# A change to a kernel

A Trainium2 kernel in raw Bass. Each change is traced through the code before it is run; then its result is given, and at the end why.

## The inputs

From the reference program:

~~~python
kernel_name = 'mk_adaln_d1_jaxref_r8_c0a7a7'
~~~

The reference program's inputs, by name, type and shape:

~~~text
L0_attn_qkv: float32 [4, 512, 256]
L0_attn_in_proj: float32 [768, 256]
L0_attn_in_proj_bias: float32 [768]
L0_attn_out_w: float32 [256, 256]
L0_attn_out_b: float32 [256]
L0_attn_alibi_slopes: float32 [16]
L0_ffn_gate_w: float32 [8, 256]
L0_ffn_w1: float32 [704, 256]
L0_ffn_w3: float32 [704, 256]
L0_ffn_w2: float32 [256, 704]
L0_ffn_a1: float32 [8, 16, 256]
L0_ffn_b1: float32 [8, 704, 16]
L0_ffn_a3: float32 [8, 16, 256]
L0_ffn_b3: float32 [8, 704, 16]
L0_ffn_a2: float32 [8, 16, 704]
L0_ffn_b2: float32 [8, 256, 16]
L0_c: float32 [4, 256]
L0_wmod: float32 [256, 1536]
~~~

## The kernel

This version passes the check below. Parts that the changes do not touch are left out, as marked.

~~~python
from contextlib import ExitStack
import concourse.bass as bass
from concourse import mybir
P = 128
ALU = mybir.AluOpType
ACT = mybir.ActivationFunctionType
BF16 = mybir.dt.bfloat16
F32 = mybir.dt.float32
U32 = mybir.dt.uint32
LN_EPS = 1e-5
GATE_FLOOR = 0.25
PROB_FLOOR = 1e-10
LORA_SCALE = 2.0
MASKED = -3e38
LN_SLOPE = 0.6931471805599453 / 2 ** 23
LN_AT_ZERO = (127 - 0.043) * 0.6931471805599453
def adaln_block(nc, x, wqkvT, bqk, bv, woT, bo, slopes, gateT, w13T, w2T, a13T, b13T, a2T, b2T, cT, wmod,
                consts, pos_rows, out):
    B, S, D = x.shape
    H = slopes.shape[0]
    DH = D // H
    F = w2T.shape[0]
    E = gateT.shape[1]
    KT = D // P
    NB = S // P
    G = 4
    NG = H // G
    NF = F // P
    FT = F - NF * P
    NFT = NF + 1
    NQK = 2 * KT
    SCALE = float(DH) ** -0.5
    assert (B, S, D, H, F, E) == (4, 512, 256, 16, 704, 8) and FT == 64 and b13T.shape[0] == P
    R_SLOPE = 6 * DH
    R_POS = R_SLOPE + 3
    R_NORM = R_SLOPE + 6
    R_ALL = R_SLOPE + 9
    Q_PART = (0, 0, 1, 0, 1, 2)
    K_PART = (0, 1, 0, 2, 1, 0)
    WIDTH1, WIDTH2 = (128, 256, 384, 512), (512, 384, 256, 128)
    START2 = (0, 512, 1024, 896)
    COLS = 1280
    def pair_units(kind, p):
        h = 2 * p
        if kind == "p1":
            return [[(h, 3, 0)], [(h, 2, 0), (h, 0, 384)], [(h + 1, 3, 0)], [(h + 1, 2, 0), (h + 1, 0, 384)], [(h, 1, 0), (h + 1, 1, 256)]]
        return [[(h, 2, 0), (h + 1, 2, 256)], [(h, 0, 0)], [(h, 1, 0), (h, 3, 384)], [(h + 1, 0, 0)], [(h + 1, 1, 0), (h + 1, 3, 384)]]
    PAIRS, LEAD = H // 2, 4
    UNITS = 5
    units = []
    for p in range(PAIRS + LEAD):
        p2 = [("p2", (p - LEAD) * UNITS + i, u) for i, u in enumerate(pair_units("p2", p - LEAD))] if p >= LEAD else []
# ... lines 53 to 57 left out
    place = {(kind, i): n for n, (kind, i, _) in enumerate(units)}
    NS = 2 * NFT
    HS = S // 2
    def attention_steps(engine, alone):
        late = {"act": {"p1": 2.1 if alone else 1.1, "p2": 0.4}, "dve": {"p1": 0.5}}.get(engine, {})
        steps = []
        for n, (kind, i, parts) in enumerate(units):
            if engine in ("pe", "act") or kind == "p1":
                steps.append((n + late.get(kind, 0), kind, (n, i, parts)))
        for p in range(PAIRS):
            end1, end2 = place["p1", UNITS * p + 4], place["p2", UNITS * p + 4]
            if engine == "dve":
                steps.append((place["p2", UNITS * p + 2] + FLOOR_LATE, "floor", 2 * p))
                steps.append((end2 + FLOOR_LATE, "floor", 2 * p + 1))
            if p % 2:
                g = p // 2
                if engine in ("act", "dve"):
                    steps.append((end1 + (1.3 if engine == "act" else 1.2) + (1.0 if alone else 0), "norm", g))
                steps.append((end1 + {"pe": NORM_LATE, "act": NORM_LATE + 0.6, "sp": NORM_LATE + 0.7, "dve": 2.7}[engine], "norm_t", g))
                if engine == "pe":
                    steps += [(end2 + SUM_LATE + 0.3 * j, "pv", (g, j)) for j in range(NB)]
                else:
                    steps.append((end2 + SUM_LATE + 1.8, "pv", g))
        steps.append((len(units) + 5, "y", 0))
        return steps
    def ffn_steps(engine, alone):
        steps = []
        own = engine == "pe"
        for n in range(NS):
            if alone:
                base, second, down = 2.0 * n, 2.0 * (n + 1) + 0.1, 2.0 * (n + 2) + 0.6
                pace = 0.08
            else:
                base = FIRST_BASE[n] if n < len(FIRST_BASE) else FIRST_BASE[-1] + STEP * (n - len(FIRST_BASE) + 1)
                second, down = base + 5.1, base + STEP + 3.1
                pace = 1.0
            if own:
                steps += [(base, "base", (n, 0)), (base + pace, "base", (n, 1)), (base + 2 * pace, "first", n), (second, "second", n),
                          (down, "down_t", n), (down + pace, "down_o", n)]
            else:
                steps += [(base + 2 * pace + 0.5, "first", n), (second + 0.5, "second", n)]
            if n % NFT == NFT - 1:
                steps.append((down + (0.5 if alone else 1.3), "weigh", n // NFT))
                steps.append((down + (0.7 if alone else 2.3), "result", n // NFT))
        return steps
    FLOOR_LATE, SUM_LATE, NORM_LATE = 2.6, 3.9, 4.8
    FIRST_BASE, STEP = (-9, -6, 1.1), 8.2
    def merged(engine, attention, ffn):
        return sorted((attention_steps(engine, not ffn) if attention else []) + (ffn_steps(engine, not attention) if ffn else []),
                      key=lambda step: step[0])
    def ring(ffn):
        return (0, 1, 2) if ffn else (0, 1, 2, 4, 5, 6, 7)
    with ExitStack() as ctx:
        def sb(name, shape, dt=F32):
            return ctx.enter_context(nc.sbuf_tensor(name, shape, dt))
        ps = ctx.enter_context(nc.psum_tensor("ps", [P, 8, 512], F32))
        ATT_BANK, FFN_BANK, T_BANK, OUT_BANK = 3, 4, 6, 7
        scratch = nc.dram_tensor("qk_scratch", (NQK * P, 3, S), BF16, kind="Internal").ap()
        const = sb("const", [P, 896])
# ... lines 117 to 127 left out
        c_t, c_silu = sb("c_t", [P, KT, B]), sb("c_silu", [P, KT, B])
        mod_t = sb("mod_t", [P, 4, KT, B])
        gates = sb("gates", [P, B, 2, D])
        slope, slope_r = sb("slope", [H, 1]), sb("slope_r", [H, 2])
        slope_p = sb("slope_p", [H, 3], BF16)
        xs = sb("xs", [P, B * NB, D])
        stats = sb("stats", [P, (B - 1) * NB, 6])
        mv1, rstd1 = sb("mv1", [P, B * NB, 2]), sb("rstd1", [P, B * NB])
# ... lines 136 to 141 left out
        QA, KA = sb("QA", [P, H, S], BF16), sb("KA", [P, H, S], BF16)
# ... lines 143 to 148 left out
        NPROB = 6
# ... lines 150 to 162 left out
        route = sb("route", [P, 11 * S])
        pickT = route[:, 0:4 * S].rearrange("p (k n) -> p k n", k=4)
        pickw = route[:, 4 * S:7 * S].rearrange("p (k n) -> p k n", k=3)
        um = route[:, 7 * S:11 * S].rearrange("p (k n) -> p k n", k=4)
        wmod_s = route[:, 0:KT * 6 * D].rearrange("p (k n) -> p k n", k=KT)
        c_wide = route[:, 3072:3072 + KT * B * P].rearrange("p (k b n) -> p k b n", k=KT, b=B)
        g_abs, g_sgn = route[:, 4096:4608], route[:, 4608:5120]
        sil, gw, tm = sb("sil", [P, 2, HS]), sb("gw", [P, 2, HS]), sb("tm", [P, 2, HS])
        act1, act2, gsum = sb("act1", [P, 2, HS]), sb("act2", [P, 2, HS]), sb("gsum", [P, 2, HS])
        per = dict(
# ... lines 173 to 186 left out
            blocks = NB if first == "ln1a" else (B - 1) * NB
            per.update({f"{first}_stat": blocks, f"{first}_aggr": blocks, f"{first}_veps": 1, f"{first}_bits": 1, f"{first}_log": 1,
                        f"{first}_seed": 1, f"{first}_poly": 8})
        once = """const_in x_in c_in wmod_in wqkv_in small_in rows_in out_w_in zero_done ffn_in cs_ready cwide_ready
            mod_ps mod_evac modt_ready gate_ps gate_abs gate_sgn gate_neg gate_floor gates_ready sl_1 sl_2 sl_3 sl_4 sl_5
            slope_wide bq_scaled const_ready""".split()
        s = {n: ctx.enter_context(nc.semaphore(n)) for n in [*per, *once]}
        block = ctx.enter_context(nc.Block())
        def wait(eng, name, b, k):
            eng.wait_ge(s[name], b * per[name] + k)
        def wait_apart(eng, name, b, k):
            value = b * per[name] + k
            if not isinstance(b, int):
                value = eng.to_reg(value)
            eng.wait_ge(s["const_ready"], 2)
            eng.wait_ge(s[name], value)
        def tile_cols(f):
            return (f * 2 * P, P) if f < NF else (NF * 2 * P, FT)
        def of_step(n):
            f, half = n % NFT, n // NFT
            return f, slice(half * HS, (half + 1) * HS), FFN_BANK + n % 2, n % 2, P if f < NF else FT
        @block.sync
        def _(sp):
            def load(dst, src, name):
                sp.dma_start(dst, src).then_inc(s[name], 16)
            xv = x.rearrange("b (i p) d -> p (b i) d", p=P)
            load(xs[:, 0:NB, :], xv[:, 0:NB, :], "x_in")
            load(c_t[:], cT.rearrange("(k p) b -> p k b", p=P), "c_in")
            load(const[:], consts, "const_in")
            load(wqkv[:], wqkvT.rearrange("(k p) n -> p k n", p=P), "wqkv_in")
            load(b_qk[:], bqk, "small_in")
            load(b_v[:], bv.rearrange("(o d) -> o d", o=1).to_broadcast([P, D]), "small_in")
            load(b_o[:], bo.rearrange("(o d) -> o d", o=1).to_broadcast([P, D]), "small_in")
            load(slope[:], slopes.rearrange("(h o) -> h o", o=1), "small_in")
            load(gate_w[:], gateT.rearrange("(k p) e -> p k e", p=P), "small_in")
            for i in range(3):
                load(QA[R_POS + i:R_POS + i + 1, :, :], pos_rows[0], "rows_in")
                load(KA[R_SLOPE + i:R_SLOPE + i + 1, :, :], pos_rows[0], "rows_in")
                load(KA[R_NORM + i:R_NORM + i + 1, :, :], pos_rows[1], "rows_in")
            load(xs[:, NB:, :], xv[:, NB:, :], "x_in")
            sp.wait_ge(s["slope_wide"], 6)
            for i in range(3):
                load(QA[R_SLOPE + i:R_SLOPE + i + 1, :, :], slope_w[:, i, :], "rows_in")
                load(KA[R_POS + i:R_POS + i + 1, :, :], slope_w[:, 3 + i, :], "rows_in")
            def regroup(b):
                for side, name in ((0, "q_out"), (1, "k_out")):
                    wait(sp, "qk_parts", b, (side + 1) * KT)
                    sp.dma_start(scratch[side * D:(side + 1) * D].rearrange("(t p) c q -> p t c q", p=P),
                                 qk_p[:, side * KT:(side + 1) * KT, :, :]).then_inc(s[name], 16)
                for side, name, dst, parts in ((0, "q_out", QA, Q_PART), (1, "k_out", KA, K_PART)):
                    wait(sp, name, b, 16)
                    src = scratch[side * D:(side + 1) * D].rearrange("(h d) c q -> d h c q", d=DH)
                    for r, part in enumerate(parts):
                        sp.dma_start(dst[r * DH:(r + 1) * DH, :, :], src[:, :, part, :]).then_inc(s["rows_landed"], 16)
            def run(ba, bf):
                for _, kind, n in merged("sp", ba is not None, bf is not None):
                    if kind == "norm_t":
                        wait(sp, "lse_evac", ba, n + 1)
                        for i in range(3):
                            sp.dma_start(QA[R_NORM + i:R_NORM + i + 1, n * G:(n + 1) * G, :],
                                         lse_t[i * G * NB:(i + 1) * G * NB, :]).then_inc(s["lse_landed"], 16)
                    elif kind == "result":
                        for i in (2 * n, 2 * n + 1):
                            wait(sp, "o_ready", bf, i + 1)
                            sp.dma_start(out[bf, i * P:(i + 1) * P, :], xs[:, bf * NB + i, :]).then_inc(s["store_done"], 16)
            regroup(0)
            run(0, None)
            with sp.Fori(0, B - 1) as b:
                regroup(b + 1)
                run(b + 1, b)
            run(None, B - 1)
            sp.wait_ge(s["store_done"], B * per["store_done"])
        @block.gpsimd
        def _(pool):
            def load(dst, src, name):
                pool.dma_start(dst, src).then_inc(s[name], 16)
            load(wmod_s, wmod.rearrange("(k p) n -> p k n", p=P), "wmod_in")
            nc.gpsimd.memset(V[:], 0.0).then_inc(s["zero_done"], 1)
            nc.gpsimd.memset(wo[:], 0.0).then_inc(s["zero_done"], 1)
            nc.gpsimd.memset(w2[:], 0.0).then_inc(s["zero_done"], 1)
            nc.gpsimd.memset(a2[:], 0.0).then_inc(s["zero_done"], 1)
            nc.gpsimd.memset(floor_c[:], PROB_FLOOR).then_inc(s["zero_done"], 1)
            nc.gpsimd.memset(half_c[:], 0.5).then_inc(s["zero_done"], 1)
            pool.wait_ge(s["zero_done"], 4)
            wov = woT.rearrange("(g c d) n -> c d g n", c=G, d=DH)
            for c in range(G):
                load(wo[32 * c:32 * c + DH, :, :], wov[c], "out_w_in")
            load(w13[:], w13T.rearrange("(k p) n -> p k n", p=P), "ffn_in")
            load(b13[:], b13T, "ffn_in")
            load(a13[:], a13T.rearrange("(k p) n -> p k n", p=P), "ffn_in")
            load(w2[:, 0:NF, :], w2T[0:NF * P].rearrange("(f p) n -> p f n", p=P), "ffn_in")
            load(w2[0:FT, NF, :], w2T[NF * P:F], "ffn_in")
            load(a2[:, 0:NF, :], a2T[0:NF * P].rearrange("(f p) n -> p f n", p=P), "ffn_in")
            load(a2[0:FT, NF, :], a2T[NF * P:F], "ffn_in")
            load(b2[:], b2T, "ffn_in")
            def front(b):
                wait(pool, "v_ready", b, NB)
                nc.gpsimd.tensor_tensor(Vsuf[:, 1], V[:, 2], V[:, 3], ALU.add).then_inc(s["vsuf_mid"], 1)
                wait(pool, "vsuf_mid", b, 1)
                nc.gpsimd.tensor_tensor(Vsuf[:, 0], V[:, 1], Vsuf[:, 1], ALU.add).then_inc(s["vsuf_ready"], 1)
            def bias_of_y(b):
                nc.gpsimd.tensor_tensor(gbias, gates[:, b, 0, :], b_o[:], ALU.mult).then_inc(s["gbias_ready"], 1)
                wait(pool, "gbias_ready", b, 1)
                for i in range(NB):
                    nc.gpsimd.tensor_tensor(xs[:, b * NB + i, :], xs[:, b * NB + i, :], gbias, ALU.add).then_inc(s["x_biased"], 1)
            def routing(b):
                wait(pool, "pickT_ready", b, 2)
                nc.gpsimd.tensor_tensor(pickw[:, 2, :], pickT[:, 1, :], pickT[:, 0, :], ALU.subtract).then_inc(s["pickd_ready"], 1)
                wait(pool, "pickT_ready", b, 4)
                for k in range(2):
                    nc.gpsimd.tensor_tensor(pickw[:, k, :], pickT[:, k, :], pickT[:, 2 + k, :], ALU.mult).then_inc(s["pickw_ready"], 1)
            def ffn(b):
                routing(b)
                for n in range(NS):
                    f, cols, _, turn, m = of_step(n)
                    wait(pool, "fa_act", b, n + 1)
                    if n >= 1:
                        wait(pool, "gsum_ready", b, n)
                    nc.gpsimd.tensor_tensor(gw[0:m, 0, :], act1[0:m, turn, :], pickT[0:m, 2, cols], ALU.mult).then_inc(s["gw_ready"], 1)
                    wait(pool, "fb_act", b, n + 1)
                    nc.gpsimd.tensor_tensor(gw[0:m, 1, :], act2[0:m, turn, :], pickT[0:m, 3, cols], ALU.mult).then_inc(s["gw_ready"], 1)
                    wait(pool, "gw_ready", b, 2 * n + 2)
                    nc.gpsimd.tensor_tensor(gsum[0:m, turn, :], gw[0:m, 0, :], gw[0:m, 1, :], ALU.add).then_inc(s["gsum_ready"], 1)
            front(0)
            pool.wait_ge(s["gates_ready"], B)
            bias_of_y(0)
            with pool.Fori(0, B - 1) as b:
                front(b + 1)
                bias_of_y(b + 1)
                ffn(b)
            ffn(B - 1)
        @block.scalar
        def _(act):
            def seed(tag, b, cols):
                wait(act, f"{tag}_log", b, 1)
                nc.scalar.activation(rstd0[:, 0:cols], logv[:, 0:cols], ACT.Exp, scale=-0.5).then_inc(s[f"{tag}_seed"], 1)
            def modulate(b, n, dst, bank):
                wait(act, f"mod{n}_now", b, 1)
                for k in range(KT):
                    wait(act, f"h{n}T_ps", b, k + 1)
                    nc.scalar.activation(dst[:, k, :], ps[:, bank + k, :], ACT.Identity, scale=modc[:, n - 1, 1, k:k + 1],
                                         bias=modc[:, n - 1, 0, k:k + 1]).then_inc(s[f"h{n}T_ready"], 1)
            def evacuate_qk(b, t):
                wait(act, "qk_ps", b, t + 1)
                if t >= 2:
                    wait(act, "qk_res", b, t - 1)
                nc.scalar.activation(qk_f[:, t % 2, :], ps[:, (t + 2) % 4, :], ACT.Identity, bias=b_qk[:, t:t + 1],
                                     scale=SCALE if t < KT else 1.0).then_inc(s["qk_evac"], 1)
            def routing(b):
                wait(act, "rdiff_ready", b, 1)
                nc.scalar.activation(rexp[:], rdiff[:], ACT.Exp).then_inc(s["rexp_ready"], 1)
                for k in range(3):
                    bank = (5, 3, 5)[k]
                    wait(act, "pick_ps", b, k + 1)
                    nc.scalar.copy(pickT[:, k, :], ps[:, bank, :]).then_inc(s["pickT_ready"], 1)
                nc.scalar.activation(pickT[:, 3, :], ps[:, 5, :], ACT.Identity, scale=-1.0, bias=half_c[:]).then_inc(s["pickT_ready"], 1)
            def run(ba, bf):
                banks = ring(bf is not None)
                for _, kind, n in merged("act", ba is not None, bf is not None):
                    if kind == "p1":
                        at, i, parts = n
                        wait(act, "p1_max", ba, i + 1)
                        for h, blk, c in parts:
                            scores = ps[:, banks[at % len(banks)], c:c + WIDTH1[blk]]
                            last = nc.scalar.activation(scores, scores, ACT.Exp, scale=-1.0, bias=shift[:, h, blk:blk + 1],
                                                        accum_out=zsum[:, h, blk:blk + 1])
                        last.then_inc(s["p1_done"], 1)
                    elif kind == "norm":
                        wait(act, "log_ready", ba, n + 1)
                        nc.scalar.activation(zinv[:], logz[:], ACT.Exp, scale=-1.0).then_inc(s["zinv_ready"], 1)
                    elif kind == "norm_t":
                        wait(act, "lse_ps", ba, n + 1)
                        if n >= 1:
                            wait(act, "lse_landed", ba, 48 * n)
                        nc.scalar.copy(lse_t[:], ps[:, ATT_BANK, :].bitcast(BF16)[0:3 * G * NB, 0:P]).then_inc(s["lse_evac"], 1)
                    elif kind == "p2":
                        at, i, parts = n
                        p, u = i // UNITS, i % UNITS
                        slot = 2 * p % NPROB
                        wait(act, "p2_ps", ba, i + 1)
                        if 2 * p >= NPROB:
                            wait(act, "pv_ps", ba, (2 * p - NPROB) // G + 1)
                        if u:
                            v = u - 1
                            nc.scalar.activation(prob[:, slot + v // 2, (v % 2) * 512:(v % 2 + 1) * 512], ps[:, banks[at % len(banks)], :],
                                                 ACT.Exp).then_inc(s["p2_exp"], 1)
                        else:
                            nc.scalar.activation(prob[:, slot:slot + 2, 1024:1280], ps[:, banks[at % len(banks)], :].rearrange("p (h n) -> p h n", h=2),
                                                 ACT.Exp).then_inc(s["p2_exp"], 1)
                    elif kind == "pv":
                        wait(act, "pv_ps", ba, n + 1)
                        nc.scalar.copy(att[:, n, :], ps[:, ATT_BANK, :]).then_inc(s["att_ready"], 1)
                    elif kind in ("first", "second"):
                        f, cols, bank, turn, m = of_step(n)
                        slot, x_ = (0, "fa") if kind == "first" else (1, "fb")
                        wait(act, x_ + "_ps", bf, n + 1)
                        if n >= 1:
                            wait(act, x_ + "_act", bf, n)
                        nc.scalar.activation(sil[0:m, slot, :], ps[0:m, bank, 0:HS], ACT.Tanh, scale=0.5).then_inc(s[x_ + "_tanh"], 1)
            act.wait_ge(s["c_in"], 16)
            nc.scalar.activation(c_silu[:], c_t[:], ACT.Silu).then_inc(s["cs_ready"], 1)
            seed("ln1a", 0, NB)
            modulate(0, 1, hT, 0)
            for t in range(NQK):
                evacuate_qk(0, t)
            seed("ln1b", 0, (B - 1) * NB)
            run(0, None)
            with act.Fori(0, B - 1) as b:
                modulate(b + 1, 1, hT, 0)
# ... lines 396 to 406 left out
        def _(dve):
            def row_stats(tag, b, first, count, mv, rstd):
                v, bits, lg, r0, a, e = [t_[:, 0:count] for t_ in (veps, vbits, logv, rstd0, ra, re)]
                for i in range(count):
                    nc.vector.bn_stats(stats[:, i, :], xs[:, first + i, :]).then_inc(s[f"{tag}_stat"], 1)
                for i in range(count):
                    wait_apart(dve, f"{tag}_stat", b, i + 1)
                    nc.vector.bn_aggr(mv[:, i, :], stats[:, i, :]).then_inc(s[f"{tag}_aggr"], 1)
                wait(dve, f"{tag}_aggr", b, count)
                nc.vector.tensor_scalar(v, mv[:, :, 1], LN_EPS, None, ALU.add).then_inc(s[f"{tag}_veps"], 1)
                wait(dve, f"{tag}_veps", b, 1)
                nc.vector.tensor_copy(bits, v.bitcast(U32)).then_inc(s[f"{tag}_bits"], 1)
                wait(dve, f"{tag}_bits", b, 1)
                nc.vector.tensor_scalar(lg, bits, LN_SLOPE, -LN_AT_ZERO, ALU.mult, ALU.add).then_inc(s[f"{tag}_log"], 1)
                poly = f"{tag}_poly"
                wait(dve, f"{tag}_seed", b, 1)
                nc.vector.tensor_tensor(a, r0, r0, ALU.mult).then_inc(s[poly], 1)
                wait(dve, poly, b, 1)
                nc.vector.tensor_tensor(a, a, v, ALU.mult).then_inc(s[poly], 1)
                wait(dve, poly, b, 2)
                nc.vector.tensor_scalar(e, a, -1.0, 1.0, ALU.mult, ALU.add).then_inc(s[poly], 1)
                wait(dve, poly, b, 3)
                nc.vector.tensor_scalar(a, e, 35 / 128, 5 / 16, ALU.mult, ALU.add).then_inc(s[poly], 1)
                wait(dve, poly, b, 4)
                nc.vector.tensor_tensor(a, a, e, ALU.mult).then_inc(s[poly], 1)
                wait(dve, poly, b, 5)
                nc.vector.scalar_tensor_tensor(out=a, in0=a, scalar=3 / 8, in1=e, op0=ALU.add, op1=ALU.mult).then_inc(s[poly], 1)
                wait(dve, poly, b, 6)
                nc.vector.scalar_tensor_tensor(out=a, in0=a, scalar=1 / 2, in1=e, op0=ALU.add, op1=ALU.mult).then_inc(s[poly], 1)
                wait(dve, poly, b, 7)
                nc.vector.scalar_tensor_tensor(out=rstd[:, 0:count], in0=a, scalar=1.0, in1=r0, op0=ALU.add, op1=ALU.mult).then_inc(s[poly], 1)
                wait(dve, poly, b, 8)
            def normalise(b, n, xhat, mv, rstd):
                for i in range(NB):
                    nc.vector.tensor_scalar(xhat[:, i, :], xs[:, b * NB + i, :], mv[:, i, 0:1], rstd[:, i:i + 1],
                                            ALU.subtract, ALU.mult).then_inc(s[f"ln{n}_xhat"], 1)
            def mod_of(b, n):
                nc.vector.tensor_copy(modc[:, n - 1].rearrange("p a k -> p (a k)"),
                                      mod_t[:, 2 * n - 2:2 * n].rearrange("p a k b -> p (a k) b")[:, :, b]).then_inc(s[f"mod{n}_now"], 1)
            def split_qk(b, t):
                wait(dve, "qk_evac", b, t + 1)
                nc.vector.tensor_copy(qk_p[:, t, 0, :], qk_f[:, t % 2, :]).then_inc(s["qk_hi"], 1)
                wait(dve, "qk_hi", b, t + 1)
                nc.vector.tensor_tensor(qk_r, qk_f[:, t % 2, :], qk_p[:, t, 0, :], ALU.subtract).then_inc(s["qk_res"], 1)
                wait(dve, "qk_res", b, t + 1)
                nc.vector.tensor_copy(qk_p[:, t, 1, :], qk_r).then_inc(s["qk_mid"], 1)
                wait(dve, "qk_mid", b, t + 1)
                nc.vector.tensor_tensor(qk_p[:, t, 2, :], qk_r, qk_p[:, t, 1, :], ALU.subtract).then_inc(s["qk_parts"], 1)
            def evacuate_v(b):
                for i in range(NB):
                    wait(dve, "v_ps", b, i // 2 * 2 + 2)
                    nc.vector.tensor_tensor(V[:, i, :, 0:DH], ps[:, 2 + i // 2, (i % 2) * D:(i % 2 + 1) * D].rearrange("p (h d) -> p h d", h=H),
                                            b_v[:].rearrange("p (h d) -> p h d", h=H), ALU.add).then_inc(s["v_ready"], 1)
# ... lines 460 to 491 left out
            def run(ba, bf):
                banks = ring(bf is not None)
                for _, kind, n in merged("dve", ba is not None, bf is not None):
# ... lines 495 to 511 left out
                    elif kind == "norm_t":
# ... lines 513 to 523 left out
                        wait(dve, "log_poly", ba, 6 * n + 5)
                        nc.vector.scalar_tensor_tensor(out=za[:], in0=za[:], scalar=1.0, in1=ze[:], op0=ALU.add, op1=ALU.mult).then_inc(s["log_poly"], 1)
                        wait(dve, "log_poly", ba, 6 * n + 6)
                        nc.vector.tensor_tensor(lse[:], lse[:], za[:], ALU.subtract).then_inc(s["lse_ready"], 1)
# ... lines 528 to 535 left out
                    elif kind == "floor":
                        slot = n % NPROB
                        wait(dve, "p2_exp", ba, UNITS * (n // 2) + 3 + 2 * (n % 2))
                        nc.vector.tensor_scalar(prob[:, slot, :], prob[:, slot, :], PROB_FLOOR, None, ALU.max).then_inc(s["p2_ready"], 1)
                    elif kind == "y":
                        wait(dve, "x_biased", ba, NB)
                        for t in range(NB // 2):
                            wait(dve, "y_ps", ba, 2 * t + 2)
# ... lines 544 to 548 left out
                            for i in (2 * t, 2 * t + 1):
                                wait(dve, "y_gated", ba, i + 1)
                                nc.vector.tensor_tensor(xs[:, ba * NB + i, :], xs[:, ba * NB + i, :], ysb[:, i % 2, :],
                                                        ALU.add).then_inc(s["x1_ready"], 1)
                    elif kind in ("first", "second"):
                        f, cols, bank, turn, m = of_step(n)
# ... lines 555 to 586 left out
            nc.vector.tensor_copy(slope_p[:, 0:1], slope[:]).then_inc(s["sl_1"], 1)
            dve.wait_ge(s["sl_1"], 1)
            nc.vector.tensor_tensor(slope_r[:, 0:1], slope[:], slope_p[:, 0:1], ALU.subtract).then_inc(s["sl_2"], 1)
            dve.wait_ge(s["sl_2"], 1)
            nc.vector.tensor_copy(slope_p[:, 1:2], slope_r[:, 0:1]).then_inc(s["sl_3"], 1)
            dve.wait_ge(s["sl_3"], 1)
            nc.vector.tensor_tensor(slope_p[:, 2:3], slope_r[:, 0:1], slope_p[:, 1:2], ALU.subtract).then_inc(s["sl_4"], 1)
            dve.wait_ge(s["sl_4"], 1)
            dve.wait_ge(s["const_in"], 16)
            for i in range(3):
                for sign in (1.0, -1.0):
                    nc.vector.tensor_scalar(slope_w[:, i if sign > 0 else 3 + i, :], slope_p[:, i:i + 1].to_broadcast([H, S]),
                                            sign, None, ALU.mult).then_inc(s["slope_wide"], 1)
            nc.vector.tensor_scalar(b_qk[:, 0:KT], b_qk[:, 0:KT], SCALE, None, ALU.mult).then_inc(s["bq_scaled"], 1)
            nc.vector.tensor_copy(ident_b[:], ident).then_inc(s["const_ready"], 1)
            nc.vector.tensor_copy(kmask_b[:], kmask).then_inc(s["const_ready"], 1)
            dve.wait_ge(s["x_in"], 32)
            dve.wait_ge(s["zero_done"], 6)
            dve.wait_ge(s["const_ready"], 2)
            dve.wait_ge(s["bq_scaled"], 1)
            row_stats("ln1a", 0, 0, NB, mv1[:, 0:NB], rstd1[:, 0:NB])
            normalise(0, 1, xhat1, mv1, rstd1)
            dve.wait_ge(s["cs_ready"], 1)
            nc.vector.tensor_copy(c_wide, c_silu[:].rearrange("p k (b o) -> p k b o", o=1).to_broadcast([P, KT, B, P])).then_inc(s["cwide_ready"], 1)
            dve.wait_ge(s["mod_ps"], 1)
            mods = ps[:, 4, 0:4 * KT * B].rearrange("p (a k b) -> p a k b", a=4, k=KT)
            for a in range(4):
                nc.vector.tensor_scalar(mod_t[:, a], mods[:, a], float(a % 2), None, ALU.add).then_inc(s["modt_ready"], 1)
            dve.wait_ge(s["modt_ready"], 4)
            mod_of(0, 1)
            for t in range(NQK):
                split_qk(0, t)
            evacuate_v(0)
            for b in range(B):
                dve.wait_ge(s["gate_ps"], b + 1)
                if b:
                    dve.wait_ge(s["gates_ready"], b)
                g = ps[:, 6 + b % 2, :]
                nc.vector.tensor_scalar(g_abs, g, -1.0, None, ALU.mult).then_inc(s["gate_neg"], 1)
                dve.wait_ge(s["gate_neg"], b + 1)
                nc.vector.tensor_tensor(g_abs, g, g_abs, ALU.max).then_inc(s["gate_abs"], 1)
                nc.vector.tensor_scalar(g_sgn, g, 0.0, 2.0, ALU.is_ge, ALU.mult).then_inc(s["gate_sgn"], 1)
                dve.wait_ge(s["gate_sgn"], b + 1)
                nc.vector.tensor_scalar(g_abs, g_abs, GATE_FLOOR, None, ALU.max).then_inc(s["gate_floor"], 1)
                dve.wait_ge(s["gate_floor"], b + 1)
                nc.vector.scalar_tensor_tensor(out=gates[:, b].rearrange("p a d -> p (a d)"), in0=g_sgn, scalar=-1.0, in1=g_abs,
                                               op0=ALU.add, op1=ALU.mult).then_inc(s["gates_ready"], 1)
            row_stats("ln1b", 0, NB, (B - 1) * NB, mv1[:, NB:], rstd1[:, NB:])
            dve.wait_ge(s["gates_ready"], B)
            run(0, None)
            with dve.Fori(0, B - 1) as b:
                nc.vector.tensor_copy(mv_now[:], mv1[:, bass.ds((b + 1) * NB, NB), 0:1]).then_inc(s["ln1_now"], 1)
                nc.vector.tensor_copy(rstd_now[:], rstd1[:, bass.ds((b + 1) * NB, NB)]).then_inc(s["ln1_now"], 1)
                mod_of(b + 1, 1)
                wait(dve, "ln1_now", b, 2)
# ... lines 642 to 657 left out
        def _(pe):
            mm = nc.tensor.matmul
            def transposes(b, n, xhat, bank):
                for k in range(KT):
                    for i in range(NB):
                        wait(pe, f"ln{n}_xhat", b, i + 1)
                        last = nc.tensor.transpose(ps[:, bank + k, i * P:(i + 1) * P], xhat[:, i, k * P:(k + 1) * P], ident)
                    last.then_inc(s[f"h{n}T_ps"], 1)
            def front(b):
                transposes(b, 1, xhat1, 0)
                wait(pe, "h1T_ready", b, KT)
                for t in range(NQK):
                    for k in range(KT):
                        last = mm(ps[:, (t + 2) % 4, :], wqkv[:, k, t * P:(t + 1) * P], hT[:, k, :], start=k == 0, stop=k == KT - 1)
                    last.then_inc(s["qk_ps"], 1)
                wait(pe, "qk_evac", b, 2)
                for i in range(NB):
                    for k in range(KT):
                        last = mm(ps[:, 2 + i // 2, (i % 2) * D:(i % 2 + 1) * D], hT[:, k, i * P:(i + 1) * P],
                                  wqkv[:, k, 2 * D:3 * D], start=k == 0, stop=k == KT - 1)
                    last.then_inc(s["v_ps"], 1)
            def targets(n):
                f, _, bank, _, _ = of_step(n)
                c0, _ = tile_cols(f)
                return [(ps[:, bank, 0:HS], c0), (ps[:, bank, HS:2 * HS], c0 + P)][:2 if f < NF else 1]
            def base(b, n, j):
                f, cols, bank, _, _ = of_step(n)
                if n == 1 and j == 0:
                    wait(pe, "pickT_ready", b, 4)
                if n >= 2 and j == 0:
                    wait(pe, "fb_act", b, n - 1)
                if j < len(targets(n)):
                    dst, c0 = targets(n)[j]
                    for k in range(KT):
                        mm(dst, w13[:, k, c0:c0 + P], h2T[:, k, cols], start=j == 0 and k == 0, stop=True, skip_group_check=True)
# ... lines 693 to 727 left out
            def run(ba, bf):
                banks = ring(bf is not None)
                norms, sums = 0, 0
                for _, kind, n in merged("pe", ba is not None, bf is not None):
                    if kind in ("p1", "p2"):
# ... lines 733 to 737 left out
                        if at >= len(banks):
                            was, j, _ = units[at - len(banks)]
                            wait(pe, "p1_done" if was == "p1" else "p2_exp", ba, j + 1)
                    if kind == "p1":
                        for h, blk, c in parts:
# ... lines 743 to 745 left out
                    elif kind == "p2":
                        if i % (2 * UNITS) == 0:
                            wait(pe, "lse_landed", ba, 48 * (i // (2 * UNITS) + 1))
                        for h, blk, c in parts:
                            mm(ps[:, banks[at % len(banks)], c:c + P], ident_b[:], kmask_b[:], start=True, stop=True)
                            last = mm(ps[:, banks[at % len(banks)], c:c + WIDTH2[blk]], KA[0:R_ALL, h, blk * P:(blk + 1) * P], QA[0:R_ALL, h, blk * P:S],
                                      start=False, stop=True, skip_group_check=True)
                        last.then_inc(s["p2_ps"], 1)
                    elif kind == "norm_t":
                        wait_apart(pe, "lse_parts", ba, n + 1)
                        if norms:
                            wait(pe, "lse_evac", ba, norms)
# ... lines 758 to 784 left out
                        if part == NB - 1:
                            last.then_inc(s["pv_ps"], 1)
                    elif kind == "y":
                        wait(pe, "att_ready", ba, NG)
                        wait(pe, "p2_exp", ba, UNITS * PAIRS)
                        for i in range(NB):
                            for g in range(NG):
# ... lines 792 to 816 left out
                    elif kind == "result":
                        wait(pe, "tm_ready", bf, n + 1)
                        for i in range(2):
                            mm(ps[:, OUT_BANK, i * D:(i + 1) * D], tm[:, 0, i * P:(i + 1) * P], b2[:], start=False, stop=True,
                               skip_group_check=True).then_inc(s["o_ps"], 1)
            pe.wait_ge(s["const_ready"], 2)
            pe.wait_ge(s["wmod_in"], 16)
            pe.wait_ge(s["cs_ready"], 1)
            for a, chunk in enumerate((0, 1, 3, 4)):
                for t in range(KT):
                    for k in range(KT):
                        last = mm(ps[:, 4, (a * KT + t) * B:(a * KT + t + 1) * B], wmod_s[:, k, chunk * D + t * P:chunk * D + (t + 1) * P],
                                  c_silu[:, k, :], start=k == 0, stop=k == KT - 1)
            last.then_inc(s["mod_ps"], 1)
            pe.wait_ge(s["wqkv_in"], 16)
            front(0)
            pe.wait_ge(s["cwide_ready"], 1)
            for b in range(B):
                if b >= 2:
                    pe.wait_ge(s["gates_ready"], b - 1)
                for n, chunk in enumerate((2, 5)):
                    for k in range(KT):
                        last = mm(ps[:, 6 + b % 2, n * D:(n + 1) * D], c_wide[:, k, b, :], wmod_s[:, k, chunk * D:(chunk + 1) * D],
                                  start=k == 0, stop=k == KT - 1)
                last.then_inc(s["gate_ps"], 1)
            pe.wait_ge(s["rows_in"], 16 * 15)
            pe.wait_ge(s["out_w_in"], 64)
            pe.wait_ge(s["ffn_in"], 128)
            pe.wait_ge(s["small_in"], 80)
            pe.wait_ge(s["gates_ready"], B)
            run(0, None)
            with pe.Fori(0, B - 1) as b:
                wait(pe, "y_gated", b, NB)
                front(b + 1)
# ... lines 851 to 855 left out
_OUT = (4, 512, 256)
def kernel(L0_attn_qkv, L0_attn_in_proj, L0_attn_in_proj_bias, L0_attn_out_w, L0_attn_out_b, L0_attn_alibi_slopes, L0_ffn_gate_w,
# ... lines 858 to 866 left out
    E, R, D = a["a1"].shape
    F = a["w1"].shape[0]
    def pair(u, v):
        cuts = list(range(0, F, 128))
        return np.concatenate([m[:, n:n + 128] for n in cuts for m in (u, v)], axis=1)
    def ranks(w):
        return w.transpose(0, 2, 1).reshape(E * R, w.shape[1])
# ... lines 874 to 888 left out
    for name, v in arrays.items():
        v = np.ascontiguousarray(v)
        feed[f"in_{name}"] = v
        args.append(nc.dram_tensor(f"in_{name}", v.shape, mybir.dt.from_np(v.dtype), kind="ExternalInput").ap())
    args.append(nc.dram_tensor("result", _OUT, F32, kind="ExternalOutput").ap())
# ... lines 894 to 896 left out
~~~

## The check

Each version is built for the chip and then run in the instruction-level simulator with its race detector on. The run must end, and the outputs must be finite and agree with the reference within bounds. A version can fail by a data race, a semaphore race, a deadlock, NaN or inf, wrong values, a read of memory that it has not written, or a refusal by the build. The simulator fills memory that was never written with NaN and refuses most reads of bytes that still belong to an earlier tile. The race detector takes semaphore waits and drains, with what follows from them, as order. Queue order serves between TensorE's matmuls and transposes, except in the row-tile case below; on another engine it does not order a compute instruction's write after an earlier compute instruction's read, whatever the distance. It also counts as data races, when nothing orders them, two engines on one PSUM bank and 32-partition quadrant, reads included; two matmuls from different row tiles of one tiling mode into one bank and quadrant; and two Pool instructions in which different Q7 cores both read or both write the same 16 partitions, the cores being counted from each operand's start partition. A wait on an engine's compute instruction covers its earlier compute instructions. Most reads of SBUF or PSUM bytes last written under another tensor's name are refused, padding included.

## Change 1, to the kernel above

~~~diff
--- before.py
+++ after.py
@@ -60,24 +60,28 @@
     HS = S // 2
     def attention_steps(engine, alone):
         late = {"act": {"p1": 2.1 if alone else 1.1, "p2": 0.4}, "dve": {"p1": 0.5}}.get(engine, {})
+        floor_late, sum_late, norm_late = (3.6, 5.9, 8.2) if alone else (2.6, 3.9, 4.8)
         steps = []
+        if alone and engine in ("pe", "act", "dve"):
+            steps += [(5.3, "gates", 0)] if engine != "dve" else []
+            steps += [] if engine == "pe" else [(len(units) + (2.1 if engine == "act" else 1.9), "statistics", 0)]
         for n, (kind, i, parts) in enumerate(units):
             if engine in ("pe", "act") or kind == "p1":
                 steps.append((n + late.get(kind, 0), kind, (n, i, parts)))
         for p in range(PAIRS):
             end1, end2 = place["p1", UNITS * p + 4], place["p2", UNITS * p + 4]
             if engine == "dve":
-                steps.append((place["p2", UNITS * p + 2] + FLOOR_LATE, "floor", 2 * p))
-                steps.append((end2 + FLOOR_LATE, "floor", 2 * p + 1))
+                steps.append((place["p2", UNITS * p + 2] + floor_late, "floor", 2 * p))
+                steps.append((end2 + floor_late, "floor", 2 * p + 1))
             if p % 2:
                 g = p // 2
                 if engine in ("act", "dve"):
                     steps.append((end1 + (1.3 if engine == "act" else 1.2) + (1.0 if alone else 0), "norm", g))
-                steps.append((end1 + {"pe": NORM_LATE, "act": NORM_LATE + 0.6, "sp": NORM_LATE + 0.7, "dve": 2.7}[engine], "norm_t", g))
+                steps.append((end1 + {"pe": norm_late, "act": norm_late + 0.6, "sp": norm_late + 0.7, "dve": 2.7}[engine], "norm_t", g))
                 if engine == "pe":
-                    steps += [(end2 + SUM_LATE + 0.3 * j, "pv", (g, j)) for j in range(NB)]
+                    steps += [(end2 + sum_late + 0.3 * j, "pv", (g, j)) for j in range(NB)]
                 else:
-                    steps.append((end2 + SUM_LATE + 1.8, "pv", g))
+                    steps.append((end2 + sum_late + 1.8, "pv", g))
         steps.append((len(units) + 5, "y", 0))
         return steps
     def ffn_steps(engine, alone):
@@ -100,13 +104,12 @@
                 steps.append((down + (0.5 if alone else 1.3), "weigh", n // NFT))
                 steps.append((down + (0.7 if alone else 2.3), "result", n // NFT))
         return steps
-    FLOOR_LATE, SUM_LATE, NORM_LATE = 2.6, 3.9, 4.8
     FIRST_BASE, STEP = (-9, -6, 1.1), 8.2
     def merged(engine, attention, ffn):
         return sorted((attention_steps(engine, not ffn) if attention else []) + (ffn_steps(engine, not attention) if ffn else []),
                       key=lambda step: step[0])
     def ring(ffn):
-        return (0, 1, 2) if ffn else (0, 1, 2, 4, 5, 6, 7)
+        return (0, 1, 2) if ffn else (0, 1, 2, 4, 5)
     with ExitStack() as ctx:
         def sb(name, shape, dt=F32):
             return ctx.enter_context(nc.sbuf_tensor(name, shape, dt))
@@ -165,8 +168,8 @@
         pickw = route[:, 4 * S:7 * S].rearrange("p (k n) -> p k n", k=3)
         um = route[:, 7 * S:11 * S].rearrange("p (k n) -> p k n", k=4)
         wmod_s = route[:, 0:KT * 6 * D].rearrange("p (k n) -> p k n", k=KT)
-        c_wide = route[:, 3072:3072 + KT * B * P].rearrange("p (k b n) -> p k b n", k=KT, b=B)
-        g_abs, g_sgn = route[:, 4096:4608], route[:, 4608:5120]
+        select = route[0:B, 3072:3072 + B * P].rearrange("p (b n) -> p b n", b=B)
+        g_abs, g_sgn, g_all = [route[0:B, c:c + 2 * D] for c in (3584, 4096, 4608)]
         sil, gw, tm = sb("sil", [P, 2, HS]), sb("gw", [P, 2, HS]), sb("tm", [P, 2, HS])
         act1, act2, gsum = sb("act1", [P, 2, HS]), sb("act2", [P, 2, HS]), sb("gsum", [P, 2, HS])
         per = dict(
@@ -187,8 +190,8 @@
             blocks = NB if first == "ln1a" else (B - 1) * NB
             per.update({f"{first}_stat": blocks, f"{first}_aggr": blocks, f"{first}_veps": 1, f"{first}_bits": 1, f"{first}_log": 1,
                         f"{first}_seed": 1, f"{first}_poly": 8})
-        once = """const_in x_in c_in wmod_in wqkv_in small_in rows_in out_w_in zero_done ffn_in cs_ready cwide_ready
-            mod_ps mod_evac modt_ready gate_ps gate_abs gate_sgn gate_neg gate_floor gates_ready sl_1 sl_2 sl_3 sl_4 sl_5
+        once = """const_in x_in x_rest_in c_in wmod_in wmod_rest_in wqkv_in small_in rows_in out_w_in zero_done ffn_in cs_ready select_ready
+            mod_ps mod_evac modt_ready gate_ps gate_abs gate_sgn gate_neg gate_floor gate_rows gate_wide gates_ready sl_1 sl_2 sl_3 sl_4 sl_5
             slope_wide bq_scaled const_ready""".split()
         s = {n: ctx.enter_context(nc.semaphore(n)) for n in [*per, *once]}
         block = ctx.enter_context(nc.Block())
@@ -223,7 +226,7 @@
                 load(QA[R_POS + i:R_POS + i + 1, :, :], pos_rows[0], "rows_in")
                 load(KA[R_SLOPE + i:R_SLOPE + i + 1, :, :], pos_rows[0], "rows_in")
                 load(KA[R_NORM + i:R_NORM + i + 1, :, :], pos_rows[1], "rows_in")
-            load(xs[:, NB:, :], xv[:, NB:, :], "x_in")
+            load(xs[:, NB:, :], xv[:, NB:, :], "x_rest_in")
             sp.wait_ge(s["slope_wide"], 6)
             for i in range(3):
                 load(QA[R_SLOPE + i:R_SLOPE + i + 1, :, :], slope_w[:, i, :], "rows_in")
@@ -260,7 +263,8 @@
         def _(pool):
             def load(dst, src, name):
                 pool.dma_start(dst, src).then_inc(s[name], 16)
-            load(wmod_s, wmod.rearrange("(k p) n -> p k n", p=P), "wmod_in")
+            wmod_v = wmod.rearrange("(k p) n -> p k n", p=P)
+            load(wmod_s[:, :, 0:2 * D], wmod_v[:, :, 0:2 * D], "wmod_in")
             nc.gpsimd.memset(V[:], 0.0).then_inc(s["zero_done"], 1)
             nc.gpsimd.memset(wo[:], 0.0).then_inc(s["zero_done"], 1)
             nc.gpsimd.memset(w2[:], 0.0).then_inc(s["zero_done"], 1)
@@ -269,6 +273,7 @@
             nc.gpsimd.memset(half_c[:], 0.5).then_inc(s["zero_done"], 1)
             pool.wait_ge(s["zero_done"], 4)
             wov = woT.rearrange("(g c d) n -> c d g n", c=G, d=DH)
+            load(wmod_s[:, :, 2 * D:], wmod_v[:, :, 2 * D:], "wmod_rest_in")
             for c in range(G):
                 load(wo[32 * c:32 * c + DH, :, :], wov[c], "out_w_in")
             load(w13[:], w13T.rearrange("(k p) n -> p k n", p=P), "ffn_in")
@@ -351,6 +356,12 @@
                             last = nc.scalar.activation(scores, scores, ACT.Exp, scale=-1.0, bias=shift[:, h, blk:blk + 1],
                                                         accum_out=zsum[:, h, blk:blk + 1])
                         last.then_inc(s["p1_done"], 1)
+                    elif kind == "gates":
+                        for b in range(B):
+                            act.wait_ge(s["gate_wide"], b + 1)
+                            nc.scalar.copy(gates[:, b].rearrange("p a d -> p (a d)"), ps[:, 6 + b % 2, :]).then_inc(s["gates_ready"], 1)
+                    elif kind == "statistics":
+                        seed("ln1b", 0, (B - 1) * NB)
                     elif kind == "norm":
                         wait(act, "log_ready", ba, n + 1)
                         nc.scalar.activation(zinv[:], logz[:], ACT.Exp, scale=-1.0).then_inc(s["zinv_ready"], 1)
@@ -389,7 +400,6 @@
             modulate(0, 1, hT, 0)
             for t in range(NQK):
                 evacuate_qk(0, t)
-            seed("ln1b", 0, (B - 1) * NB)
             run(0, None)
             with act.Fori(0, B - 1) as b:
                 modulate(b + 1, 1, hT, 0)
@@ -537,6 +547,9 @@
                         slot = n % NPROB
                         wait(dve, "p2_exp", ba, UNITS * (n // 2) + 3 + 2 * (n % 2))
                         nc.vector.tensor_scalar(prob[:, slot, :], prob[:, slot, :], PROB_FLOOR, None, ALU.max).then_inc(s["p2_ready"], 1)
+                    elif kind == "statistics":
+                        dve.wait_ge(s["x_rest_in"], 16)
+                        row_stats("ln1b", 0, NB, (B - 1) * NB, mv1[:, NB:], rstd1[:, NB:])
                     elif kind == "y":
                         wait(dve, "x_biased", ba, NB)
                         for t in range(NB // 2):
@@ -600,39 +613,36 @@
             nc.vector.tensor_scalar(b_qk[:, 0:KT], b_qk[:, 0:KT], SCALE, None, ALU.mult).then_inc(s["bq_scaled"], 1)
             nc.vector.tensor_copy(ident_b[:], ident).then_inc(s["const_ready"], 1)
             nc.vector.tensor_copy(kmask_b[:], kmask).then_inc(s["const_ready"], 1)
-            dve.wait_ge(s["x_in"], 32)
+            nc.vector.tensor_copy(select, const[0:B, 0:B].rearrange("p (b o) -> p b o", o=1).to_broadcast([B, B, P])).then_inc(s["select_ready"], 1)
+            dve.wait_ge(s["x_in"], 16)
             dve.wait_ge(s["zero_done"], 6)
             dve.wait_ge(s["const_ready"], 2)
             dve.wait_ge(s["bq_scaled"], 1)
             row_stats("ln1a", 0, 0, NB, mv1[:, 0:NB], rstd1[:, 0:NB])
             normalise(0, 1, xhat1, mv1, rstd1)
-            dve.wait_ge(s["cs_ready"], 1)
-            nc.vector.tensor_copy(c_wide, c_silu[:].rearrange("p k (b o) -> p k b o", o=1).to_broadcast([P, KT, B, P])).then_inc(s["cwide_ready"], 1)
-            dve.wait_ge(s["mod_ps"], 1)
             mods = ps[:, 4, 0:4 * KT * B].rearrange("p (a k b) -> p a k b", a=4, k=KT)
-            for a in range(4):
+            for a in range(2):
+                dve.wait_ge(s["mod_ps"], 1)
                 nc.vector.tensor_scalar(mod_t[:, a], mods[:, a], float(a % 2), None, ALU.add).then_inc(s["modt_ready"], 1)
-            dve.wait_ge(s["modt_ready"], 4)
+            dve.wait_ge(s["modt_ready"], 2)
             mod_of(0, 1)
             for t in range(NQK):
                 split_qk(0, t)
             evacuate_v(0)
-            for b in range(B):
-                dve.wait_ge(s["gate_ps"], b + 1)
-                if b:
-                    dve.wait_ge(s["gates_ready"], b)
-                g = ps[:, 6 + b % 2, :]
-                nc.vector.tensor_scalar(g_abs, g, -1.0, None, ALU.mult).then_inc(s["gate_neg"], 1)
-                dve.wait_ge(s["gate_neg"], b + 1)
-                nc.vector.tensor_tensor(g_abs, g, g_abs, ALU.max).then_inc(s["gate_abs"], 1)
-                nc.vector.tensor_scalar(g_sgn, g, 0.0, 2.0, ALU.is_ge, ALU.mult).then_inc(s["gate_sgn"], 1)
-                dve.wait_ge(s["gate_sgn"], b + 1)
-                nc.vector.tensor_scalar(g_abs, g_abs, GATE_FLOOR, None, ALU.max).then_inc(s["gate_floor"], 1)
-                dve.wait_ge(s["gate_floor"], b + 1)
-                nc.vector.scalar_tensor_tensor(out=gates[:, b].rearrange("p a d -> p (a d)"), in0=g_sgn, scalar=-1.0, in1=g_abs,
-                                               op0=ALU.add, op1=ALU.mult).then_inc(s["gates_ready"], 1)
-            row_stats("ln1b", 0, NB, (B - 1) * NB, mv1[:, NB:], rstd1[:, NB:])
-            dve.wait_ge(s["gates_ready"], B)
+            for a in (2, 3):
+                dve.wait_ge(s["mod_ps"], 2)
+                nc.vector.tensor_scalar(mod_t[:, a], mods[:, a], float(a % 2), None, ALU.add).then_inc(s["modt_ready"], 1)
+            dve.wait_ge(s["gate_ps"], 1)
+            g = ps[0:B, 5, :]
+            nc.vector.tensor_scalar(g_abs, g, -1.0, None, ALU.mult).then_inc(s["gate_neg"], 1)
+            dve.wait_ge(s["gate_neg"], 1)
+            nc.vector.tensor_tensor(g_abs, g, g_abs, ALU.max).then_inc(s["gate_abs"], 1)
+            nc.vector.tensor_scalar(g_sgn, g, 0.0, 2.0, ALU.is_ge, ALU.mult).then_inc(s["gate_sgn"], 1)
+            dve.wait_ge(s["gate_sgn"], 1)
+            nc.vector.tensor_scalar(g_abs, g_abs, GATE_FLOOR, None, ALU.max).then_inc(s["gate_floor"], 1)
+            dve.wait_ge(s["gate_floor"], 1)
+            nc.vector.scalar_tensor_tensor(out=g_all, in0=g_sgn, scalar=-1.0, in1=g_abs, op0=ALU.add, op1=ALU.mult).then_inc(s["gate_rows"], 1)
+            dve.wait_ge(s["gate_rows"], 1)
             run(0, None)
             with dve.Fori(0, B - 1) as b:
                 nc.vector.tensor_copy(mv_now[:], mv1[:, bass.ds((b + 1) * NB, NB), 0:1]).then_inc(s["ln1_now"], 1)
@@ -751,6 +761,12 @@
                             last = mm(ps[:, banks[at % len(banks)], c:c + WIDTH2[blk]], KA[0:R_ALL, h, blk * P:(blk + 1) * P], QA[0:R_ALL, h, blk * P:S],
                                       start=False, stop=True, skip_group_check=True)
                         last.then_inc(s["p2_ps"], 1)
+                    elif kind == "gates":
+                        pe.wait_ge(s["gate_rows"], 1)
+                        for b in range(B):
+                            if b >= 2:
+                                pe.wait_ge(s["gates_ready"], b - 1)
+                            mm(ps[:, 6 + b % 2, :], select[:, b, :], g_all, start=True, stop=True).then_inc(s["gate_wide"], 1)
                     elif kind == "norm_t":
                         wait_apart(pe, "lse_parts", ba, n + 1)
                         if norms:
@@ -785,6 +801,8 @@
                         if part == NB - 1:
                             last.then_inc(s["pv_ps"], 1)
                     elif kind == "y":
+                        if bf is None:
+                            pe.wait_ge(s["out_w_in"], 64)
                         wait(pe, "att_ready", ba, NG)
                         wait(pe, "p2_exp", ba, UNITS * PAIRS)
                         for i in range(NB):
@@ -822,29 +840,29 @@
             pe.wait_ge(s["const_ready"], 2)
             pe.wait_ge(s["wmod_in"], 16)
             pe.wait_ge(s["cs_ready"], 1)
-            for a, chunk in enumerate((0, 1, 3, 4)):
+            def modulation(a, chunk):
                 for t in range(KT):
                     for k in range(KT):
                         last = mm(ps[:, 4, (a * KT + t) * B:(a * KT + t + 1) * B], wmod_s[:, k, chunk * D + t * P:chunk * D + (t + 1) * P],
                                   c_silu[:, k, :], start=k == 0, stop=k == KT - 1)
-            last.then_inc(s["mod_ps"], 1)
+                return last
+            modulation(0, 0)
+            modulation(1, 1).then_inc(s["mod_ps"], 1)
             pe.wait_ge(s["wqkv_in"], 16)
             front(0)
-            pe.wait_ge(s["cwide_ready"], 1)
-            for b in range(B):
-                if b >= 2:
-                    pe.wait_ge(s["gates_ready"], b - 1)
-                for n, chunk in enumerate((2, 5)):
-                    for k in range(KT):
-                        last = mm(ps[:, 6 + b % 2, n * D:(n + 1) * D], c_wide[:, k, b, :], wmod_s[:, k, chunk * D:(chunk + 1) * D],
-                                  start=k == 0, stop=k == KT - 1)
-                last.then_inc(s["gate_ps"], 1)
+            pe.wait_ge(s["wmod_rest_in"], 16)
+            pe.wait_ge(s["modt_ready"], 2)
+            modulation(2, 3)
+            modulation(3, 4).then_inc(s["mod_ps"], 1)
+            for n, chunk in enumerate((2, 5)):
+                for k in range(KT):
+                    last = mm(ps[0:B, 5, n * D:(n + 1) * D], c_silu[:, k, :], wmod_s[:, k, chunk * D:(chunk + 1) * D], start=k == 0, stop=k == KT - 1)
+            last.then_inc(s["gate_ps"], 1)
             pe.wait_ge(s["rows_in"], 16 * 15)
-            pe.wait_ge(s["out_w_in"], 64)
+            pe.wait_ge(s["select_ready"], 1)
+            run(0, None)
             pe.wait_ge(s["ffn_in"], 128)
             pe.wait_ge(s["small_in"], 80)
-            pe.wait_ge(s["gates_ready"], B)
-            run(0, None)
             with pe.Fori(0, B - 1) as b:
                 wait(pe, "y_gated", b, NB)
                 front(b + 1)
~~~

### Trace

1. Hunks in order.
 - attention_steps: late values become (3.6, 5.9, 8.2) when alone; new steps "gates" at 5.3 (pe, act) and "statistics" near len(units)+2 (act, dve).
 - ring alone: banks (0,1,2,4,5) instead of seven.
 - route: `select` 3072:3584 and `g_abs, g_sgn, g_all` at 3584, 4096, 4608, on partitions 0:4; c_wide goes.
 - Semaphores: x_rest_in, wmod_rest_in, select_ready, gate_rows, gate_wide in; cwide_ready out.
 - sp: later xs rows signal x_rest_in.
 - pool: wmod loaded in two column pieces.
 - act: copies banks 6/7 into gates; the ln1b seed moves.
 - dve: select copy, x_in 16, mod_t in two halves, gate arithmetic on `ps[0:B, 5, :]`, ln1b moved.
 - pe: "gates" matmuls; modulation split in two; gate product into bank 5; waits for out_w, ffn and small moved; `gates_ready` B removed before run(0, None).

2. Route space: KT*6*D = 3072, so wmod_s ends where select begins. select ends at 3584 and g_all at 5120, below 11*512 = 5632. The pieces are disjoint. pickw (2048:3584) is written by Pool in routing, after its wait on `gates_ready` B, which follows all four select matmuls through gate_wide. No clash.

3. Is every column piece of wmod loaded before its read? Chunks 0 and 1 are columns 0:512, under wmod_in. Chunks 3, 4, 2, 5 lie in 512:1536, under `pe.wait_ge(s["wmod_rest_in"], 16)`. Each of those semaphores has one DMA. xs splits likewise: rows 0:NB under x_in 16, the rest under x_rest_in 16 before row_stats("ln1b"). Closed.

4. Gate operands: lhsT c_silu[:,k,:] is [128,4] and the output is 4 partitions by 256 columns. n=0 completes before n=1 starts, so the second start clears bits but not the finished data. The Trainium skill's PSUM page says first_mm clears bits over the bank, not data. The broadcast has K=4, M=128, N=512, which is one bank. The DVE chain has at most one PSUM tensor input each time. Its waits gate_neg, gate_sgn, gate_floor and gate_rows cover each read after write, gate_sgn also covering the earlier gate_abs.

5. Does removing `modt_ready` 4 leave mod_t[:,2:4] unordered for later mod_of? DVE waits on gate_neg, a later instruction of its own, which covers the earlier writes. Closed. gates are now written by ACT; Pool waits for gates_ready B, and DVE "y" waits on x_biased, which follows. Closed too.

6. Do the new steps deadlock? PE units 0..5 come before 5.3. Unit 5 waits for p1_done of unit 0, done by ACT at 2.1. PE then needs gate_rows, which DVE issues before run. Broadcast b=2 waits gates_ready 1, from ACT at 5.3 after units 0..3, all issued. Banks 6 and 7 are outside the ring. No cycle.

7. Later timings: 40 p1 + 40 p2 units give 80. Pair 7 p2 starts at 75. pv g=2 ends on PE at 69+5.9+0.9 = 75.8, before unit 76; ACT's exp at 75.4 for unit 75 needs only that. The unseen interleaving puts pair 7's end1 near 59, so norm_t is near 67.2, before 70, where lse_landed 192 is needed. pv g=1 runs 63.9 to 64.8 and does not straddle it. DVE statistics at 81.9 wants the ACT seed at 82.1; ACT's last exp is at 79.4. No cycle is seen.

8. Banks 4 and 5 at the start of the alone run. DVE order is split_qk, evacuate_v, then `dve.wait_ge(s["mod_ps"], 2)` and two reads of `mods` in bank 4 on all partitions, then `dve.wait_ge(s["gate_ps"], 1)` and three reads of `g` in bank 5. PE order is modulation(2,3), modulation(3,4), gate matmuls, `rows_in` 240, `select_ready` 1, run(0, None). Units 0,1,2,3,4 take banks 0,1,2,4,5. The wait `if at >= len(banks)` begins at at=5. So unit 3 overwrites bank 4 and unit 4 overwrites bank 5.

9. What orders DVE's reads before those writes? mod_ps and gate_ps go from PE to DVE, the wrong way. `modt_ready` 2 is reached by a=0,1 only. rows_in depends on slope_wide, early on DVE; select_ready is earlier than ln1a. gate_rows is waited for by PE only at 5.3, after units 3 and 4. p1_done of unit 0 would cover the reads, through p1_max, but it is first waited for by unit 5. The old order was `pe.wait_ge(s["gates_ready"], B)` ahead of run, and it is removed.

10. Could the left-out lines of run (733 to 737, 743 to 745) hold it? They are unchanged. What units 0..2 need after front is rows_landed, which descends from qk_parts, and V's evacuation, signalled by v_ready. Both DVE increments come before the mods and g reads, so neither covers them. A wait there on modt_ready or gate_rows is impossible or unlikely: gate_rows is new, and unchanged lines cannot name it. An unseen wait on another late DVE event cannot be excluded entirely.

11. Would timing save it? rows_landed takes several DMA round trips, so DVE would normally have read by then. The detector counts only semaphore waits and drains, with what follows from them, as order here, and PE write against DVE read of one bank and quadrant 0 is a conflict. Values would probably still come out right.

12. Ln1b's move: Pool's bias_of_y(1) writes xs rows read by ln1b, but front(1) first waits v_ready of batch 1, after DVE's run(0). Ordered. out_w_in 64 is waited for before "y"; ffn_in and small_in before the loop.

13. Weighing: deadlock, coverage and values close on the printed lines. The remaining fault is the unordered reuse of bank 4 by unit 3 (against reads of mods) and of bank 5 by unit 4 (against reads of g), met in the first units of run(0, None). The forecast is a data race, with the omitted lines of run as the remaining doubt.

Verdict before the run: it fails with a data race (chance of passing: 22 in 100).

### Result

The version failed with a data race.

~~~text
PsumBankConflict: PSUM bank conflict (core 0): PE WRITE(ps) and the earlier DVE READ(ps) both use PSUM bank 4, partitions 0-31, and nothing orders them: the earlier instruction is DVE instruction #62 and engine PE is only synchronized with DVE instructions through #60.
Prior Instruction I-1530 : DVE TensorScalarPtr wait:S[mod_ps]>=2 out=[dt.float32@mod_t_set+24:[[32, 128], [1, 8]]] in=[dt.float32@ps_set+2072:[[4096, 128], [1, 8]], 1] op0=AluOpType.add reverse0=False op1=AluOpType.bypass reverse1=False apply_transpose=False is_tensor_scalar_addr=False is_scalar_tensor_tensor=False is_tensor_tensor_scan=False negate_second_output=False  update:S[modt_ready]++1
Current Instruction I-3105 :  PE Matmult out=[dt.float32@ps_set+2048:[[4096, 128], [1, 384]]] in=[dt.bfloat16@KA_set+512:[[8192, 102], [1, 384]], dt.bfloat16@QA_set+768:[[8192, 102], [1, 128]]] start_tensor_calc=True stop_tensor_calc=True tile_size=(128, 128) tile_position=(0, 0) 
~~~

## Trying a fix

Step 9 found it. DVE #62 is I-1530, the `a` = 3 read of `mods`, raising modt_ready in bank 4; I-3105 is unit 3's write there. PE covers only #60. Unit 4 repeats the slip in bank 5. One wait on gate_sgn, after DVE's last read, cures both.

~~~diff
--- before.py
+++ after.py
@@ -861,4 +861,5 @@
             pe.wait_ge(s["rows_in"], 16 * 15)
             pe.wait_ge(s["select_ready"], 1)
+            pe.wait_ge(s["gate_sgn"], 1)
             run(0, None)
             pe.wait_ge(s["ffn_in"], 128)
~~~

The gate_sgn instruction is the last DVE read of bank 5 and follows both late reads of bank 4, so its completion orders them all before unit 3 and unit 4. It needs only gate_ps, which PE has already issued, so no cycle arises, and its count never exceeds 1. The broadcasts stay inside the run. The remaining risk is a second fault in left-out lines, such as shared tiles used by the moved statistics. Chance of passing: 80 in 100.

The patched version deadlocked.

~~~text
DeadlockException: Deadlock detected!
simulate(): machine quiescent with 11 timeline(s) still parked — deadlock:
  Core 0: ACT waits for PE, PE waits for ACT.
  The program has branches, so an instruction said to be still to come may never run.
  Core 0: ACT is stuck at I-831 (TensorCopy, kernel.py:389): pv_ps (Sem150) is 3 and must be >= 4. PE I-3539 (Matmult, kernel.py:798) would add 1, but comes 28 instructions after I-3511, where PE is stuck; 4 more instructions would add to it.
  Core 0: PE is stuck at I-3511 (EventSemaphore, just before kernel.py:810): att_ready (Sem151) is 3 and must be >= 4. ACT I-831 (TensorCopy, kernel.py:389) would add 1, but ACT is stuck at it; 4 more instructions would add to it.
[cut]
~~~

### A second try, on top of the first

The bank race is gone; a fault that it hid shows, in a message that is cut. PE is stuck in "y" on att_ready 4, ACT on pv_ps 4. The last p2 unit is likely number 79. With `sum_late` 5.9 the sums of group 3 sort at 79 + 5.9 + 0.3j: 84.9, 85.2, 85.5, 85.8. "y" stays at 80 + 5 = 85, so PE enters it after one part, before the part that raises pv_ps. The old 3.9 ended them at 83.8. The line that gave the lone run 5.9 set this off. "y" must sort after the last "pv" step on every engine, ACT's at 86.7 included. Moving "y" to 87 when alone supplies that, keeps the new late values and leaves the merged run unchanged.

~~~diff
--- before.py
+++ after.py
@@ -83,5 +83,5 @@
                 else:
                     steps.append((end2 + sum_late + 1.8, "pv", g))
-        steps.append((len(units) + 5, "y", 0))
+        steps.append((len(units) + (7 if alone else 5), "y", 0))
         return steps
     def ffn_steps(engine, alone):
~~~

At 87 PE reaches "y" with all four parts of group 3 issued, so pv_ps reaches 4, ACT copies `att` and att_ready reaches 4. DVE's floors end at 82.6 and its statistics start at 81.9, both still before "y". Earlier groups already passed in this run. What remains is the first pass through the loop, which the simulator has not reached: its banks, the moved waits and left-out lines could hide another race. Chance of passing: 82 in 100.

The patched version passed the check.

The run confirms that both faults are gone in the simulator; the patched version was not run on a chip. It cures both, but units 0 to 2 no longer overlap DVE's late reads. Bank 5 was never reported alone. Try 1's "needs only gate_ps" is false: `mod_ps` 2 and `gate_neg` come first. Try 2's "on every engine" is false: ACT has no "y" branch. Its unit 79 was a guess at left-out lines.

## Why change 1 failed

The rule that decides the first fault is the check's: two engines on one PSUM bank and quadrant need an order, reads included. The Trainium skill's PSUM page asks for the same semaphore guard. Before the change, `pe.wait_ge(s["gates_ready"], B)` ahead of `run(0, None)` gave it for every such read.

The second rule is that an engine issues its steps in sorted order. A step that waits for another engine's reply must therefore sort after the step that makes the reply possible. On PE, "y" waits for `att_ready`, which needs the `pv_ps` of the part `NB - 1`. Before the change the smaller `SUM_LATE` kept that part ahead of "y".

On a chip nothing arbitrates between the two engines: an overlap would raise `PSUM_COLLISION` and can give wrong data, though DMA latency before the units may usually hide it (not run).

The trace in hindsight. The forecast of a data race was right, by the real cause: steps 8 and 9 decided it, and the result settles step 10's doubt about left-out lines for bank 4.

Step 7, "No cycle is seen", misses a cycle, and step 13, "deadlock, coverage and values close", is false: the first try's run ended in that deadlock. Step 7 worked out the sums of g=2 and did not repeat the sum for g=3 against "y", which kept its fixed offset. The patched version is free of it, with "y" at 87 in the lone run. The unit order rests on lines 53 to 57, left out, and step 11's timing is a guess.

To carry over. When a change removes or moves a wait that stood before a reused ring of PSUM banks, list the last accesses of each bank by other engines, reads and writes alike, and find the wait, or the chain of waits, that carries their completion to the first new writer. When schedule offsets grow, recheck every fixed offset, such as that of "y", against the last producer step.
